# A change to a kernel

A Trainium2 kernel in Tile. Each change is traced through the code before it is run; then its result is given, and at the end why.

## The inputs

The reference program's inputs, by name, type and shape:

~~~text
x: float32 [32, 128, 64, 64]
L0_conv_kernels: float32 [4, 128, 128, 3, 3]
L0_conv_fc_w: float32 [4, 128]
L0_conv_fc_b: float32 [4]
L1_attn_w_down: float32 [16, 128]
L1_attn_b_down: float32 [16]
L1_attn_in_proj_w: float32 [48, 16]
L1_attn_in_proj_b: float32 [48]
L1_attn_out_proj_w: float32 [16, 16]
L1_attn_out_proj_b: float32 [16]
L1_attn_w_up: float32 [128, 16]
L1_attn_b_up: float32 [128]
L1_attn_gate: float32 [1]
L1_attn_ln_gamma: float32 [128]
L1_attn_ln_beta: float32 [128]
L1_ffn_W: float32 [128, 128]
L1_ffn_V: float32 [128, 128]
L1_ffn_gamma: float32 [128]
L1_ffn_beta: float32 [128]
~~~

## The kernel

This version passes the check below. Parts that the changes do not touch are left out, as marked.

~~~python
from contextlib import ExitStack
import concourse.bass as bass
import concourse.tile as tile
from concourse import mybir
from concourse.masks import make_identity
from concourse._compat import with_exitstack
F32 = mybir.dt.float32
AF = mybir.ActivationFunctionType
ALU = mybir.AluOpType
AX = mybir.AxisListType
P = 128
EPS = 1e-5
H = W = 64
T = H * W
BLK = 512
NBLK = T // BLK
NK = 4
NH = 4
HD = 4
DK = NH * HD
WIN = 144
HALF = WIN // 2
NWG = 7
GT = NWG * WIN
GH = GT // 2
CH = 128
SUB = 16
NR = 20
# ... lines 29 to 60 left out
):
    nc = tc.nc
    NB = x.shape[0]
# ... lines 64 to 66 left out
    ctx.enter_context(nc.allow_non_contiguous_dma(reason="small weights laid out once"))
    const = ctx.enter_context(tc.tile_pool(name="const", bufs=1))
    dram = ctx.enter_context(tc.tile_pool(name="dram", bufs=1, space=bass.MemoryType.DRAM))
    x2_d = dram.tile([NB, P, T], F32, name="x2_d")
    z_d = dram.tile([NB, P, T], F32, name="z_d")
# ... lines 72 to 108 left out
    fWT = const.tile([P, P], F32, name="fWT")
    nc.sync.dma_start(fWT, ffn_WT)
    fVT = const.tile([P, P], F32, name="fVT")
# ... lines 112 to 114 left out
    bdr = const.tile([P, DK], F32, name="bdr")
    nc.sync.dma_start(bdr, b_down.partition_broadcast(P))
    ipr = const.tile([P, 3 * DK], F32, name="ipr")
    nc.sync.dma_start(ipr, in_proj_b.partition_broadcast(P))
    ipT = const.tile([DK, 3 * DK], F32, name="ipT")
    nc.sync.dma_start(ipT, in_projT)
    okf = const.tile([P, 1], F32, name="okf")
    oki = const.tile([P, 1], mybir.dt.int32, name="oki")
    with tc.tile_pool(name="sb1", bufs=1) as sb1, tc.tile_pool(
        name="ps1", bufs=1, space=bass.MemoryType.PSUM
    ) as ps1:
# ... lines 126 to 136 left out
        nc.vector.tensor_reduce(xmax, xm, axis=AX.X, op=ALU.max)
# ... lines 138 to 142 left out
        nc.vector.scalar_tensor_tensor(qk, r_ps, xmax, ipr, ALU.mult, ALU.add)
        pr_ = sb1.tile([P, NH, HD], F32, name="pr_")
# ... lines 145 to 147 left out
        sm = sb1.tile([P, NH], F32, name="sm")
        nc.vector.tensor_reduce(sm, pr_, axis=AX.X, op=ALU.add)
        smx = sb1.tile([P, 1], F32, name="smx")
        nc.vector.tensor_reduce(smx, sm, axis=AX.X, op=ALU.max)
        nc.vector.tensor_scalar(okf, smx, 60.0 / HD**-0.5, None, ALU.is_le)
        nc.vector.tensor_copy(oki, okf)
    okv = const.tile([P, 1], mybir.dt.int32, name="okv")
    with tc.tile_pool(name="sb2", bufs=1) as sb2, tc.tile_pool(
        name="ps2", bufs=1, space=bass.MemoryType.PSUM
    ) as ps2:
# ... lines 158 to 162 left out
        nc.vector.tensor_reduce(vr, va_, axis=AX.X, op=ALU.add)
        vt_ = ps2.tile([P, P], F32, name="vt_")
        nc.tensor.transpose(vt_, vr.to_broadcast([P, P]), ident)
        vm = sb2.tile([P, 1], F32, name="vm")
        nc.vector.tensor_reduce(vm, vt_, axis=AX.X, op=ALU.max)
# ... lines 168 to 174 stand in the diff
            keep = pa.enter_context(tc.tile_pool(name="keep", bufs=1))
            big = pa.enter_context(tc.tile_pool(name="big", bufs=2))
            one = pa.enter_context(tc.tile_pool(name="one", bufs=1))
            two = pa.enter_context(tc.tile_pool(name="two", bufs=2))
            sml = pa.enter_context(tc.tile_pool(name="sml", bufs=2))
            p_sc = pa.enter_context(tc.tile_pool(name="p_sc", bufs=1, space=bass.MemoryType.PSUM))
            p_nm = pa.enter_context(tc.tile_pool(name="p_nm", bufs=2, space=bass.MemoryType.PSUM))
            p_1 = pa.enter_context(tc.tile_pool(name="p_1", bufs=1, space=bass.MemoryType.PSUM))
            def sc_tile():
                return p_sc.tile([P, 4, BLK], F32, name="sc")
            def nm_tile():
                return p_nm.tile([P, BLK], F32, name="nm")
            def kept(shape, name, fill=None):
                t = keep.tile(shape, F32, name=name)
                if fill is not None:
# ... lines 190 to 192 left out
            for i, n in enumerate(("wqB", "wkB", "wvB")):
                t = kept([P, P], n, 0.0)
                for g in range(NQ):
                    r = slice(16 * g, 16 * g + 16)
                    nc.sync.dma_start(t[r, r], in_projT[:, i * DK : (i + 1) * DK])
                wqkv.append(t)
# ... lines 199 to 202 left out
            for g in range(NQ):
                r = slice(16 * g, 16 * g + 16)
# ... lines 205 to 210 left out
            mqk = kept([P, 2 * NH], "mqk")
            nc.vector.tensor_reduce(
                mqk, memb.rearrange("p (q g) -> p g q", q=4), axis=AX.X, op=ALU.add
            )
            m16 = kept([P, 8], "m16")
            nc.vector.tensor_reduce(
                m16, ident.rearrange("p (g k) -> p g k", k=16), axis=AX.X, op=ALU.add
            )
            mvt = kept([P, 2, 2, 2, NH, HD], "mvt")
            for q1 in range(2):
                for u in range(2):
                    nc.vector.tensor_copy(
                        mvt[:, q1, :, u],
                        m16.rearrange("p (b h o) -> p b h o", b=2, o=1).to_broadcast([P, 2, NH, HD]),
                    )
            VEf = kept([P, NWG * NQ * NH * NR + 32 - NR], "VE", 0.0)
            VE = VEf[:, 0 : NWG * NQ * NH * NR].rearrange("p (w h o) -> p w h o", h=NH, o=NR)
            VTf = kept([P, NWG * NQ * NR + 32 - NR], "VT", 0.0)
            VT = VTf[:, 0 : NWG * NQ * NR].rearrange("p (w o) -> p w o", o=NR)
            for h in range(NH):
# ... lines 231 to 248 left out
            nc.vector.tensor_reduce(aw[:, DK:NR], bv, axis=AX.X, op=ALU.add)
# ... lines 250 to 255 left out
            wps = nm_tile()
            wmn = kept([P, 1], "wmn")
            for q in range(4):
                r = slice(32 * q, 32 * q + NR)
                nc.tensor.matmul(wps[r, 0:P], aw, wuT, start=True, stop=True)
                nc.vector.tensor_reduce(wmn[r], wps[r, 0:P], axis=AX.X, op=ALU.add)
                nc.vector.tensor_scalar_mul(wmn[r], wmn[r], 1.0 / P)
                nc.vector.tensor_scalar(
                    wc[r], wps[r, 0:P], wmn[r], ghalf[r], ALU.subtract, ALU.mult
                )
            gbp = nm_tile()
# ... lines 267 to 273 left out
            nc.vector.tensor_reduce(
                r4,
                ident.rearrange("p (q r) -> p r q", q=4)[:, 0:2],
                axis=AX.X,
                op=ALU.add,
# ... lines 279 to 283 left out
            s4 = kept([P, NH], "s4")
            nc.vector.tensor_reduce(
                s4,
                ident.rearrange("p (q r) -> p r q", q=4)[:, NR : NR + NH],
                axis=AX.X,
                op=ALU.add,
            )
            nc.vector.tensor_copy(
                spr[:, 0:DK].rearrange("p (h f) -> p h f", f=HD),
                s4.rearrange("p (h o) -> p h o", o=1).to_broadcast([P, NH, HD]),
            )
            nc.vector.tensor_copy(spr[:, DK:NR], s4)
            gx = kept([P, H + 2, W + 2], "gx", 0.0)
            base = [HALF * (q // 2) + 2 * GT * (q % 2) for q in range(4)]
            nc.scalar.preload_act_table_set("natural_log_exp_and_others")
            def inv_dev(dst, var, t, pool):
                l = pool.tile([P, t], F32, name=f"rl{t}")
                nc.scalar.activation(l, var, AF.Ln, bias=eps)
                y = pool.tile([P, t], F32, name=f"ry{t}")
                nc.scalar.activation(y, l, AF.Exp, scale=-0.5)
                nc.vector.tensor_mul(l, y, y)
# ... lines 305 to 312 stand in the diff
                        nc.tensor.matmul(
                            var[32 * c : 32 * c + 32, 0:UNIT],
                            avg[:, 32 - r : 64 - r],
                            sq[:, s],
                            start=(r == 0),
                            stop=(r == 1),
# ... lines 319 to 324 stand in the diff
                        nc.tensor.matmul(
                            ps[:, c, UNIT * r : UNIT * (r + 1)],
                            row[32 * c : 32 * c + 32, r],
                            rs[32 * c : 32 * c + 32],
                            start=True,
# ... lines 330 to 343 stand in the diff
                    nc.tensor.matmul(ps, cen, src[:, s], start=True, stop=True)
                    nc.scalar.activation(
# ... lines 346 to 382 stand in the diff
                nc.vector.tensor_add(co, lg_ps[:, 0:NK], fcb)
                nc.scalar.activation(co, co, AF.Exp, scale=-1.0)
                nc.vector.tensor_scalar(co, co, 1e30, 1.0, ALU.min, ALU.add)
                nc.vector.reciprocal(co, co)
                nc.scalar.activation(co, co, AF.Exp)
                cs = sml.tile([P, 1], F32, name="cs")
                nc.vector.tensor_reduce(cs, co, axis=AX.X, op=ALU.add)
                nc.vector.reciprocal(cs, cs)
                nc.vector.tensor_scalar(co, co, cs, gr, ALU.mult, ALU.mult)
                wb = one.tile([P, 9, P], F32, name="wb")
                nc.vector.tensor_scalar_mul(wb, kT[:, 0], co[:, 0:1])
                for k in range(1, NK):
# ... lines 395 to 403 stand in the diff
                    for t in range(9):
                        di, dj = t // 3, t % 3
                        nc.tensor.matmul(
                            ps,
                            wb[:, t, :],
                            gx[:, 8 * i + di : 8 * i + di + 8, dj : dj + W],
# ... lines 410 to 416 stand in the diff
                        gm,
                        gx[:, 1 + 8 * i : 9 + 8 * i, 1 : W + 1],
# ... lines 419 to 434 stand in the diff
                    for q in range(4):
                        o = base[q] + k * GH
                        nc.tensor.matmul(
                            ps[32 * q : 32 * q + 32, k, 0:GH],
                            wd,
                            zt[:, o : o + GH],
                            start=True,
                            stop=True,
                        )
# ... lines 444 to 450 stand in the diff
                    xb.rearrange("p (u m j) -> p m u j", u=2, j=16),
                )
                gf = gt[:, 0].rearrange("p m d -> p (m d)")
                qs = one.tile([P, GT], F32, name="qs")
                ks = one.tile([P, GT], F32, name="ks")
                ps = sc_tile()
                for i, wt in enumerate((wqB, wkB)):
                    for c in range(2):
                        n = 32 - c
                        nc.tensor.matmul(
                            ps[:, 2 * i + c, 0 : 16 * n],
                            wt,
                            gf[:, BLK * c : BLK * c + 16 * n],
# ... lines 464 to 467 left out
                nc.scalar.activation(
                    qs.rearrange("p (m d r) -> p m d r", m=NWG, r=9),
                    pf[:, 0:GT].rearrange("p (m r d) -> p m d r", m=NWG, r=9),
                    AF.Identity,
# ... lines 472 to 479 stand in the diff
                        [P, NWG, 8, DK]
                    ),
                )
                kt = one.tile([P, 2, NWG, NH, 16], F32, name="kt")
                for u in range(2):
                    for h in range(NH):
                        nc.gpsimd.tensor_scalar_mul(
                            kt[:, u, :, h, :],
                            ks.rearrange("p (m t) -> p m t", t=WIN)[:, :, P:WIN],
                            mqk[:, NH * u + h : NH * u + h + 1],
                        )
                ps = sc_tile()
                for m in range(NWG):
                    nc.tensor.matmul(
                        ps[:, m // 4, P * (m % 4) : P * (m % 4 + 1)],
                        gf[:, WIN * m : WIN * m + P],
# ... lines 496 to 499 left out
                for m in range(NWG):
                    nc.tensor.matmul(
                        ps[:, 2 + m // 4, P * (m % 4) : P * (m % 4 + 1)],
                        gtt[:, m].rearrange("p g k -> p (g k)"),
# ... lines 504 to 508 left out
                nc.scalar.copy(
                    VEv,
                    pf[:, 0 : NWG * P].rearrange("p (w h f) -> p w h f", h=NH, f=HD),
                )
                nc.vector.tensor_mul(
                    VT.rearrange("p (m g) o -> p m g o", g=NQ)[:, :, :, 0:DK],
                    pf[:, 2 * BLK : 2 * BLK + NWG * P].rearrange("p (m g o) -> p m g o", g=NQ, o=DK),
                    mvt.rearrange("p a b u h f -> p (a b u) (h f)")
# ... lines 517 to 525 stand in the diff
                    o = slice(WIN * (s % 3), WIN * (s % 3 + 1))
                    for h in range(2):
                        for q in range(4):
                            v = NR * (NH * (NQ * m + 2 * q + u) + 2 * hp + h)
                            nc.tensor.matmul(
                                ap[32 * q : 32 * q + 32, o],
                                VEf[:, v : v + 32],
                                ex[:, q, h, :],
                                start=(hp == 0 and h == 0),
                                stop=(hp == 1 and h == 1),
                            )
                    if hp == 0:
                        for q in range(4):
                            v = NR * (NQ * m + 2 * q + u)
                            nc.tensor.matmul(
                                ap[32 * q : 32 * q + 32, o],
                                VTf[:, v : v + 32],
                                ext[:, q // 2, :],
                                start=False,
                                stop=False,
                            )
                    elif s % 3 == 2 or s == 2 * NWG - 1:
# ... lines 548 to 554 stand in the diff
                    qe = two.tile([P, NH, WIN], F32, name="qe")
                    for h in range(NH):
                        nc.gpsimd.tensor_scalar_mul(
                            qe[:, h, :], qs[:, o : o + WIN], mqk[:, NH * u + h : NH * u + h + 1]
                        )
                    for hp in range(2):
                        ps = sc_tile()
                        for q in range(4):
                            r = slice(32 * q, 32 * q + 32)
                            nc.tensor.matmul(
                                ps[:, q, 0 : 2 * WIN],
                                ks[r, o : o + P],
                                qe[r, 2 * hp : 2 * hp + 2, :],
# ... lines 568 to 570 left out
                        if hp == 0:
                            for q in range(4):
                                r = slice(32 * q, 32 * q + 32)
                                t = 64 * (q % 2)
                                nc.tensor.matmul(
                                    ps[t : t + 64, q, 2 * WIN : 3 * WIN],
                                    kt[r, u, m],
                                    qs[r, o : o + WIN],
                                    start=True,
                                    stop=True,
                                )
                        if held is not None:
                            weighted(*held)
                        if hp == 0 and s % 3 == 0:
                            ap = p_1.tile([P, BLK], F32, name="av")
                        ex = exs[:, hp]
                        nc.scalar.activation(
                            ex.rearrange("p q h t -> p q (h t)"),
                            ps[:, :, 0 : 2 * WIN],
                            AF.Exp,
                            scale=HD**-0.5,
                        )
                        if hp == 0:
                            ext = one.tile([P, 2, WIN], F32, name="ext")
                            for i in range(2):
                                nc.scalar.activation(
                                    ext[64 * i : 64 * i + 64],
                                    ps[64 * i : 64 * i + 64, i::2, 2 * WIN : 3 * WIN],
                                    AF.Exp,
# ... lines 600 to 640 stand in the diff
                        r = slice(32 * q, 32 * q + NR)
                        nc.tensor.matmul(ps[:, q, 0:GH], wc[r], av[r, c], start=True, stop=True)
                    zs = zt[:, 0 : 4 * GT].rearrange("p (a t) -> p a t", a=2)[:, :, c]
                    nc.vector.scalar_tensor_tensor(
                        zs, ps[:, 0:2, 0:GH], gbc, zs, ALU.add, ALU.add
                    )
                    zs = zt[:, HALF : HALF + 4 * GT].rearrange("p (a t) -> p a t", a=2)[:, :, c]
                    if k < 3:
                        nc.vector.tensor_add(zs, zs, ps[:, 2:4, 0:GH])
                    else:
# ... lines 651 to 723 stand in the diff
            NG5 = NH * (HD + 1)
            avg = keep.tile([P, 2 * P], F32, name="avg")
            nc.vector.memset(avg, 0.0)
            nc.vector.memset(avg[:, P : P + 1], 1.0 / P)
            row = keep.tile([P, NBLK, P], F32, name="row")
            nc.vector.tensor_copy(
                row, ident[:, 0:NBLK].rearrange("p (i o) -> p i o", o=1).to_broadcast([P, NBLK, P])
# ... lines 731 to 745 left out
            for q in range(4):
# ... lines 747 to 749 left out
                for u in range(2):
                    r = slice(32 * q + 16 * u, 32 * q + 16 * u + 16)
# ... lines 752 to 758 left out
            nc.vector.tensor_reduce(
                five,
                ident.rearrange("p (h f) -> p h f", f=32)[:, :, HD],
                axis=AX.X,
                op=ALU.add,
            )
            nc.vector.tensor_add(bk, bk, five)
            aw = keep.tile([DK, NH, HD + 1], F32, name="aw")
            nc.sync.dma_start(aw[:, :, 0:HD], out_proj_w.rearrange("e (h f) -> e h f", f=HD))
            bv = keep.tile([DK, NH, HD], F32, name="bv")
# ... lines 769 to 772 left out
            nc.vector.tensor_reduce(aw[:, :, HD], bv, axis=AX.X, op=ALU.add)
# ... lines 774 to 779 left out
            with tc.tile_pool(name="ps0", bufs=1, space=bass.MemoryType.PSUM) as ps0:
# ... lines 781 to 785 left out
            big = pa.enter_context(tc.tile_pool(name="big", bufs=2))
            one = pa.enter_context(tc.tile_pool(name="one", bufs=1))
            wrk = pa.enter_context(tc.tile_pool(name="wrk", bufs=2))
            sml = pa.enter_context(tc.tile_pool(name="sml", bufs=3))
# ... lines 790 to 792 left out
            gx = keep.tile([P, H + 2, W + 2], F32, name="gx")
# ... lines 794 to 797 left out
            for i in range(2):
                va = keep.tile([HALF, 2 * NWG, NH, 32], F32, name=f"va{i}")
# ... lines 800 to 806 left out
                return p_av.tile([P, BLK], F32, name="av")
            def norm(src, dst):
                var = av_tile()
                for i in range(NBLK):
# ... lines 811 to 813 left out
                    sq = wrk.tile([P, BLK], F32, name="sq")
# ... lines 815 to 819 left out
                rs = wrk.tile([P, BLK], F32, name="rs")
# ... lines 821 to 823 left out
            def spread(rs, i):
                ps = mm_tile()
                nc.tensor.matmul(ps, row[:, i, :], rs, start=True, stop=True)
                return ps
            def front(b):
                xt = big.tile([P, T], F32, name="xt")
# ... lines 830 to 832 left out
                st = sml.tile([P, NBLK, 6], F32, name="st")
# ... lines 834 to 839 left out
                gm = sml.tile([P, 1], F32, name="gm")
# ... lines 841 to 870 left out
                wb = one.tile([P, 9, P], F32, name="wb")
# ... lines 872 to 889 left out
                zt = big.tile([P, T + 8], F32, name="zt")
                nc.gpsimd.memset(zt[:, T:], 0.0)
                rs = norm(xt, zt)
# ... lines 893 to 897 left out
            def attention(zt):
                base = [HALF * (q // 2) + 2 * GT * (q % 2) for q in range(4)]
                xb = one.tile([P, 2 * GT], F32, name="xb")
# ... lines 901 to 920 left out
                for g in range(8):
# ... lines 922 to 926 left out
                    qs = wrk.tile([P, GT], F32, name="qs")
                    ks = wrk.tile([P, 2, GH], F32, name="ks")
                    for wt in (wq, wk):
# ... lines 930 to 934 left out
                        if wt is wq:
                            for c in range(2):
                                nc.scalar.activation(
# ... lines 938 to 940 left out
                                    bias=bq,
# ... lines 942 to 944 left out
                    va = vas[g % 2]
# ... lines 946 to 960 left out
                    for m in range(nw):
                        o = m * WIN
                        for pr in range(2):
# ... lines 964 to 974 left out
                            nc.vector.tensor_reduce(
# ... lines 976 to 979 left out
                                axis=AX.X,
# ... lines 981 to 994 left out
                    av = wrk.tile([P, GT], F32, name="avs")
                    for m0 in range(0, nw, 3):
                        ms = range(m0, min(m0 + 3, nw))
                        ap = av_tile()
                        for m in ms:
                            o = m * WIN
                            for pr in range(2):
# ... lines 1002 to 1012 left out
                                ex = sml.tile([HALF, 2, 2 * WIN], F32, name="ex")
# ... lines 1014 to 1016 left out
                                for j in range(2):
                                    h = 2 * pr + j
                                    for c in range(2):
                                        nc.tensor.matmul(
                                            ap[32 * h : 32 * h + 32, (m - m0) * WIN : (m - m0 + 1) * WIN],
                                            va[:, 2 * m + c, h, :],
                                            ex[:, j, c * WIN : (c + 1) * WIN],
# ... lines 1024 to 1026 left out
                        n = len(ms) * WIN
                        nc.scalar.copy(av[:, m0 * WIN : m0 * WIN + n], ap[:, 0:n])
                    n = nt // 8
                    ps = sc_tile()
                    tp = ps.rearrange("p a b -> p (a b)").rearrange("p (i h f) -> p i h f", h=NH, f=32)
                    for i in range(8):
                        nc.tensor.transpose(
                            tp[:n, i].rearrange("p h f -> p (h f)"), av[:, i * n : (i + 1) * n], ident
                        )
                    rd = sml.tile([P, 8, NH, 1], F32, name="rd")
                    nc.vector.reciprocal(rd[:n], tp[:n, :, :, HD : HD + 1])
                    on = sml.tile([P, 8, NH, HD + 1], F32, name="on")
                    nc.vector.tensor_mul(
                        on[:n], tp[:n, :, :, 0 : HD + 1], rd[:n].to_broadcast([n, 8, NH, HD + 1])
# ... lines 1041 to 1048 left out
                    oc = one.tile([NG5, GT], F32, name="oc")
                    nc.scalar.copy(
                        oc[:, 0:nt].rearrange("p (a b) -> p a b", a=2), ps[:NG5, :, 0 : 4 * n]
                    )
                    if t0 == 0:
                        nc.vector.tensor_scalar_mul(oc[:, 0:HALF], oc[:, 0:HALF], 2.0)
                    if t0 == 3 * GT:
                        nc.vector.tensor_scalar_mul(oc[:, GT - HALF : GT], oc[:, GT - HALF : GT], 2.0)
                    for i in range(2):
# ... lines 1058 to 1065 left out
                        s = slice(t0 + 4 * n * i, t0 + 4 * n * (i + 1))
                        if q < 2:
                            nc.vector.scalar_tensor_tensor(
                                zt[:, s], ps[:, 0 : 4 * n], gb, zt[:, s], ALU.add, ALU.add
# ... lines 1070 to 1072 left out
                nc.vector.tensor_scalar_add(zt[:, 4 * GT : T], zt[:, 4 * GT : T], gb)
            def tail(b, xt, zt):
                rs = norm(zt, zt)
                for i in range(NBLK):
                    s = slice(i * BLK, (i + 1) * BLK)
                    ps = spread(rs, i)
                    nc.vector.scalar_tensor_tensor(zt[:, s], zt[:, s], gam, ps, ALU.mult, ALU.mult)
# ... lines 1080 to 1093 stand in the diff
                nxt = front(b + 1) if b + 1 < NB else None
                attention(cur[1])
                tail(b, *cur)
                cur = nxt
    with tc.If(small > 0) as arm:
        images()
    with arm.Else():
        images_by_shift()
# ... lines 1102 to 1108 stand in the diff
    nc.vector.tensor_mul(shf, bmv[:, 0:1], scl)
    nc.vector.tensor_sub(shf, fb, shf)
    def by_runs():
        with ExitStack() as pb:
            zp = pb.enter_context(tc.tile_pool(name="zp", bufs=NSTR + 1))
            xp = pb.enter_context(tc.tile_pool(name="xp", bufs=2))
            hp = pb.enter_context(tc.tile_pool(name="hp", bufs=2))
            kp = pb.enter_context(tc.tile_pool(name="kp", bufs=1))
            p_v = pb.enter_context(tc.tile_pool(name="p_v", bufs=2, space=bass.MemoryType.PSUM))
            NG = NB // NI
            zs = {}
            def load(g):
                if g < NG:
                    zs[g] = zp.tile([P, NI, NRUN, RUN], F32, name="zr")
                    for i in range(NI):
                        nc.sync.dma_start(
                            zs[g][:, i].rearrange("p c r -> p (c r)"), z_d[g * NI + i]
                        )
            for g in range(NSTR + 1):
                load(g)
            def stream(j):
                yw = []
                for i in range(2):
                    y = kp.tile([P, NI, NRUN], F32, name=f"yw{j}_{i}")
                    nc.vector.memset(y, 0.0)
                    yw.append(y)
                for g in range(j, NG, NSTR):
                    zt = zs[g]
                    for r in range(RUN - WARM, RUN):
                        y, z = yw[r % 2][:, :, 1:], zt[:, :, 0 : NRUN - 1, r]
                        if r == RUN - WARM:
                            nc.scalar.activation(y, z, AF.Sigmoid, bias=shf, scale=scl)
                        else:
                            h = hp.tile([P, NI, NRUN], F32, name=f"h{j}")
# ... lines 1143 to 1146 left out
                            nc.vector.scalar_tensor_tensor(
                                h[:, :, 1:], z, scl, ps[:, :, 1:], ALU.mult, ALU.add
                            )
                            nc.scalar.activation(y, h[:, :, 1:], AF.Sigmoid, bias=shf)
                        yield
                    prev = yw[(RUN - 1) % 2]
                    for r in range(RUN):
                        h = hp.tile([P, NI, NRUN], F32, name=f"h{j}")
                        ps = p_v.tile([P, NI, NRUN], F32, name=f"v{j}")
                        nc.tensor.matmul(ps, fVT, prev, start=True, stop=True)
                        nc.vector.scalar_tensor_tensor(
                            h, zt[:, :, :, r], scl, ps, ALU.mult, ALU.add
                        )
                        prev = zt[:, :, :, r]
                        nc.scalar.activation(prev, h, AF.Sigmoid, bias=shf)
                        yield
# ... lines 1163 to 1169 left out
            step = 0
# ... lines 1171 to 1178 left out
    def by_steps():
        with ExitStack() as pb:
# ... lines 1181 to 1187 left out
            def load(k):
                s = slice(k * CH, (k + 1) * CH)
                zk = io.tile([P, NB, CH], F32, name="zk")
                nc.sync.dma_start(zk, z_d[:, :, s].rearrange("b c t -> c b t"))
                xk = io.tile([P, NB, CH], F32, name="xk")
                nc.sync.dma_start(xk, x2_d[:, :, s].rearrange("b c t -> c b t"))
                return zk, xk
# ... lines 1195 to 1230 left out
def kernel(**inputs):
# ... lines 1232 to 1261 left out
    for name, v in given.items():
        v = _np.ascontiguousarray(v)
        arrays[f"in_{name}_dram"] = v
        args.append(
            nc.dram_tensor(
# ... lines 1267 to 1269 left out
    for i, (shape, dtype) in enumerate(_OUTS):
        dt = _mybir.dt.from_np(_np.dtype(dtype))
        args.append(nc.dram_tensor(f"out_{i}_dram", shape, dt, kind="ExternalOutput").ap())
# ... lines 1273 to 1276 left out
~~~

## The check

Each version is built for the chip and then run in the instruction-level simulator with its race detector on. The run must end, and the outputs must be finite and agree with the reference within bounds. A version can fail by a data race, a semaphore race, a deadlock, NaN or inf, wrong values, a read of memory that it has not written, or a refusal by the build. The simulator fills memory that was never written with NaN and refuses most reads of bytes that still belong to an earlier tile. Tile gives a tile its slot at its first write; tiles of one tag take their slots in the order in which the code first writes them, while other ready work may be reordered; a deadlock over slots is found when the kernel is built.

## Change 1, to the kernel above

~~~diff
--- before.py
+++ after.py
@@ -168,7 +168,7 @@
         nc.vector.tensor_scalar(vm, vm, 1.2, None, ALU.is_le)
         nc.vector.tensor_copy(okv, vm)
     contr = nc.values_load(okv[0:1, 0:1], min_val=0, max_val=1)
-    bnst = const.tile([P, NB * NBLK, 6], F32, name="bnst")
+    bnmv = const.tile([P, NB, 2], F32, name="bnmv")
     small = nc.values_load(oki[0:1, 0:1], min_val=0, max_val=1)
     def images():
         with ExitStack() as pa:
@@ -305,8 +305,8 @@
                 nc.vector.scalar_tensor_tensor(l, var, EPS, l, ALU.add, ALU.mult)
                 nc.vector.tensor_scalar(l, l, -0.5, 1.5, ALU.mult, ALU.add)
                 nc.vector.tensor_mul(dst, y, l)
-            def spread_dev(sq, tag):
-                var = p_1.tile([P, BLK], F32, name=tag)
+            def deviations(sq):
+                var = p_1.tile([P, BLK], F32, name="va")
                 for r in range(2):
                     for c in range(4):
                         s = slice(BLK * c + UNIT * r, BLK * c + UNIT * (r + 1))
@@ -319,6 +319,8 @@
                         )
                 rs = two.tile([P, UNIT], F32, name="rs")
                 inv_dev(rs, var[:, 0:UNIT], UNIT, one)
+                return rs
+            def spread(rs):
                 ps = sc_tile()
                 for r in range(2):
                     for c in range(4):
@@ -330,14 +332,10 @@
                             stop=True,
                         )
                 return ps.rearrange("p c t -> p (c t)")
-            def squares(late):
-                if not late:
-                    return one.tile([P, 4 * BLK], F32, name="sq")
-                return one.tile([P, 2, 4, 2, WIN], F32, name="ex")
-            def flat(t):
-                return t if len(t.shape) == 2 else t.rearrange("p a q h t -> p (a q h t)")[:, 0 : 4 * BLK]
-            def centre(src, dst, h, late):
-                sq = flat(squares(late))
+            def part(h):
+                return slice(4 * BLK * h, 4 * BLK * (h + 1))
+            def centre(src, dst, h, tag):
+                sq = one.tile([P, 4 * BLK], F32, name=tag)
                 for i in range(4 * h, 4 * h + 4):
                     s = slice(i * BLK, (i + 1) * BLK)
                     ps = nm_tile()
@@ -346,37 +344,43 @@
                         sq[:, (i - 4 * h) * BLK : (i - 4 * h + 1) * BLK], ps, AF.Square
                     )
                     nc.vector.tensor_copy(dst[:, s], ps)
-                    yield 1
+                    yield 0.86, 0.8 if i % 4 < 3 else 1.2
                 return sq
             def load(b):
+                while b and ("conv", b - 1) not in done:
+                    yield
                 for i in range(4):
                     nc.sync.dma_start(
                         gx[:, 1 + 16 * i : 17 + 16 * i, 1 : W + 1], x[b, :, 16 * i : 16 * i + 16, :]
                     )
+                yield 0, 12
                 st = sml.tile([P, NBLK, 6], F32, name="st")
                 for i in range(NBLK):
                     nc.vector.bn_stats(st[:, i, :], gx[:, 1 + 8 * i : 9 + 8 * i, 1 : W + 1])
                 mv = sml.tile([P, 2], F32, name="mv")
                 nc.vector.bn_aggr(mv, st.rearrange("p i s -> p (i s)"))
+                yield 0, 6
                 gm_ps = nm_tile()
                 nc.tensor.matmul(gm_ps[:, 0:1], grp, mv[:, 0:1], start=True, stop=True)
                 gm = sml.tile([P, 1], F32, name="gm")
                 nc.vector.tensor_copy(gm, gm_ps[:, 0:1])
-                yield 1
-                nc.gpsimd.tensor_scalar(
-                    gx[:, 1 : H + 1, 1 : W + 1], gx[:, 1 : H + 1, 1 : W + 1], gm, None, ALU.subtract
-                )
+                ngm = sml.tile([P, 1], F32, name="ngm")
+                nc.vector.tensor_scalar_mul(ngm, gm, -1.0)
+                for i in range(4):
+                    g = gx[:, 1 + 16 * i : 17 + 16 * i, 1 : W + 1]
+                    nc.scalar.activation(g, g, AF.Identity, bias=ngm)
                 dev = sml.tile([P, 1], F32, name="dev")
                 nc.vector.tensor_sub(dev, mv[:, 0:1], gm)
                 cv = sml.tile([P, 1], F32, name="cv")
                 nc.vector.scalar_tensor_tensor(cv, dev, dev, mv[:, 1:2], ALU.mult, ALU.add)
                 gv_ps = nm_tile()
+                yield 0.1, 1.0
                 nc.tensor.matmul(gv_ps[:, 0:1], grp, cv, start=True, stop=True)
                 gr = sml.tile([P, 1], F32, name="gr")
                 inv_dev(gr, gv_ps[:, 0:1], 1, sml)
                 pl = one.tile([P, P], F32, name="pl")
                 nc.vector.tensor_scalar_mul(pl, dev.to_broadcast([P, P]), gr)
-                yield 1
+                yield 0.1, 2.5
                 lg_ps = nm_tile()
                 nc.tensor.matmul(lg_ps[:, 0:NK], pl, fcwT, start=True, stop=True)
                 co = sml.tile([P, NK], F32, name="co")
@@ -395,9 +399,12 @@
                     nc.vector.scalar_tensor_tensor(
                         wb, kT[:, k], co[:, k : k + 1], wb, ALU.mult, ALU.add
                     )
-                yield 1
-                return wb, gm
-            def conv(wb, gm):
+                yield 0.1, 7.0
+                done["load", b] = wb, gm
+            def conv(b):
+                while ("load", b) not in done or (b > 1 and ("x2", b - 2) not in done):
+                    yield
+                wb, gm = done["load", b]
                 xt = big.tile([P, T], F32, name="xt")
                 for i in range(NBLK):
                     ps = nm_tile()
@@ -410,7 +417,8 @@
                             start=(t == 0),
                             stop=(t == 8),
                         )
-                        yield 1
+                        if t < 8:
+                            yield 0.86, 0
                     nc.vector.scalar_tensor_tensor(
                         xt[:, i * BLK : (i + 1) * BLK].rearrange("p (h w) -> p h w", w=W),
                         ps.rearrange("p (h w) -> p h w", w=W),
@@ -419,16 +427,26 @@
                         ALU.add,
                         ALU.add,
                     )
-                return xt
-            def project(xt):
+                    yield 0.86, 0
+                done["conv", b] = xt
+            def project(b):
+                while ("conv", b) not in done or (b > 1 and ("tail", b - 2) not in done):
+                    yield
+                yield 0, 1.0
+                xt = done["conv", b]
                 zt = big.tile([P, T + 8], F32, name="zt")
                 nc.gpsimd.memset(zt[:, T:], 0.0)
-                for h in range(2):
-                    sq = yield from centre(xt, zt, h, False)
-                    ps = spread_dev(sq, "va")
-                    s = slice(4 * BLK * h, 4 * BLK * (h + 1))
-                    nc.vector.tensor_mul(zt[:, s], zt[:, s], ps)
-                    yield 1
+                sq = yield from centre(xt, zt, 0, "sq")
+                rs = deviations(sq)
+                yield 0.9, 0
+                sq = yield from centre(xt, zt, 1, "sq")
+                ps = spread(rs)
+                nc.vector.tensor_mul(zt[:, part(0)], zt[:, part(0)], ps)
+                rs = deviations(sq)
+                yield 2.0, 4.5
+                ps = spread(rs)
+                nc.vector.tensor_mul(zt[:, part(1)], zt[:, part(1)], ps)
+                yield 1.1, 2.6
                 xb = two.tile([P, 2 * GT], F32, name="w8")
                 ps = sc_tile()
                 for k in range(4):
@@ -444,7 +462,9 @@
                 nc.scalar.activation(
                     xb.rearrange("p (k t) -> p k t", k=4), ps[:, :, 0:GH], AF.Identity, bias=bd
                 )
-                yield 1
+                yield 3.4, 4.8
+                while b and ("sets", b - 1) not in done:
+                    yield
                 gt = one.tile([P, 2, 9 * NWG, DK], F32, name="gt")
                 nc.vector.transpose(
                     gt.rearrange("p c m d -> p m c d"),
@@ -472,8 +492,8 @@
                     bias=bqB,
                 )
                 nc.scalar.activation(ks, pf[:, 2 * BLK : 2 * BLK + GT], AF.Identity, bias=bkB)
-                yield 1
-                gtt = one.tile([P, NWG, 8, 16], F32, name="gtt")
+                yield 3.4, 2.6
+                gtt = xb[:, 0 : NWG * P].rearrange("p (m g k) -> p m g k", m=NWG, g=8)
                 nc.gpsimd.tensor_copy(
                     gtt,
                     gf.rearrange("p (m r d) -> p m r d", r=9, d=DK)[:, :, 8:9].to_broadcast(
@@ -517,9 +537,12 @@
                     .rearrange("p (m g) o -> p m g o", m=1)
                     .to_broadcast([P, NWG, NQ, DK]),
                 )
-                yield 1
-                return zt, qs, ks, kt
-            def attend(zt, qs, ks, kt):
+                yield 4.6, 2.0
+                done["proj", b] = zt, qs, ks, kt
+            def attend(b):
+                while ("proj", b) not in done:
+                    yield
+                zt, qs, ks, kt = done["proj", b]
                 av = two.tile([P, 2 * GT], F32, name="w8")
                 def weighted(s, ap, hp, ex, ext):
                     u, m = s // NWG, s % NWG
@@ -548,7 +571,7 @@
                         c = slice(WIN * (s - s % 3), WIN * (s + 1))
                         nc.vector.tensor_copy(av[:, c], ap[:, 0 : WIN * (s % 3 + 1)])
                 held = None
-                exs = squares(True)
+                exs = one.tile([P, 2, 4, 2, WIN], F32, name="ex")
                 for s in range(2 * NWG):
                     u, m = s // NWG, s % NWG
                     o = m * WIN
@@ -600,41 +623,53 @@
                                     scale=HD**-0.5,
                                 )
                         held = (s, ap, hp, ex, ext)
-                        yield 1
+                        yield (1.3, 1.8) if hp == 0 else (1.3, 0.8)
+                    if s == NWG:
+                        done["sums", b, 0] = av, zt
                 weighted(*held)
-                yield 1
-                cd = one.tile([P, GT // 4], F32, name="cd")
+                yield 0.5, 0
+                done["sums", b, 1] = av, zt
+                done["sets", b] = True
+            def divide(b, u):
+                while ("sums", b, u) not in done or (u and ("div", b, 0) not in done):
+                    yield
+                yield 0, 0.8
+                av, zt = done["sums", b, u]
+                t = slice(GT * u, GT * (u + 1))
+                cd = two.tile([P, GT // 8], F32, name="cd")
                 for q in range(4):
                     nc.sync.dma_start(
                         cd[32 * q : 32 * q + 32],
-                        av[32 * q + DK : 32 * q + NR].rearrange("h (c t) -> h c t", c=8),
+                        av[32 * q + DK : 32 * q + NR, t].rearrange("h (c t) -> h c t", c=8),
                     )
                 nc.vector.reciprocal(cd, cd)
                 for q in range(4):
                     nc.sync.dma_start(
-                        av[32 * q + NR : 32 * q + NR + NH].rearrange("h (c t) -> h c t", c=8),
+                        av[32 * q + NR : 32 * q + NR + NH, t].rearrange("h (c t) -> h c t", c=8),
                         cd[32 * q : 32 * q + 32],
                     )
-                yield 1
+                yield 0, 11.0
                 ps = sc_tile()
-                for c in range(4):
+                for c in range(2):
                     for q in range(4):
                         r = slice(32 * q, 32 * q + NR + NH)
+                        o = GT * u + GH * c
                         nc.tensor.matmul(
                             ps[32 * q : 32 * q + 32, c, 0:GH],
                             spr[r],
-                            av[r, GH * c : GH * (c + 1)],
+                            av[r, o : o + GH],
                             start=True,
                             stop=True,
                         )
-                av4 = av.rearrange("p (c t) -> p c t", c=4)
-                nc.vector.tensor_mul(av4, av4, ps[:, :, 0:GH])
-                nc.vector.tensor_scalar_mul(av[0:32, 0:HALF], av[0:32, 0:HALF], 2.0)
-                nc.vector.tensor_scalar_mul(
-                    av[32:64, 2 * GT - HALF :], av[32:64, 2 * GT - HALF :], 2.0
-                )
-                yield 1
-                for k in range(4):
+                av2 = av[:, t].rearrange("p (c t) -> p c t", c=2)
+                nc.vector.tensor_mul(av2, av2, ps[:, 0:2, 0:GH])
+                if u == 0:
+                    nc.vector.tensor_scalar_mul(av[0:32, 0:HALF], av[0:32, 0:HALF], 2.0)
+                else:
+                    e = slice(2 * GT - HALF, 2 * GT)
+                    nc.vector.tensor_scalar_mul(av[32:64, e], av[32:64, e], 2.0)
+                yield 1.8, 1.7
+                for k in (2 * u, 2 * u + 1):
                     ps = sc_tile()
                     c = slice(GH * k, GH * (k + 1))
                     for q in range(4):
@@ -651,73 +686,88 @@
                         nc.vector.tensor_add(zs[:, 0], zs[:, 0], ps[:, 2, 0:GH])
                         n = GH - WIN
                         nc.vector.tensor_add(zs[:, 1, 0:n], zs[:, 1, 0:n], ps[:, 3, 0:n])
-                    yield 1
+                    yield 0.9, 2.6
+                done["div", b, u] = True
+            def tail(b):
+                while ("div", b, 1) not in done:
+                    yield
+                xt, zt = done["conv", b], done["proj", b][0]
                 nc.vector.tensor_scalar_add(zt[:, 4 * GT : T], zt[:, 4 * GT : T], gbc)
-            def tail(b, xt, zt):
-                for h in range(2):
-                    s = slice(4 * BLK * h, 4 * BLK * (h + 1))
-                    sq = flat(squares(True))
-                    nc.scalar.activation(sq, zt[:, s], AF.Square)
-                    ps = spread_dev(sq, "av")
+                def squares(h):
+                    sq = one.tile([P, 4 * BLK], F32, name="sq3")
+                    nc.scalar.activation(sq, zt[:, part(h)], AF.Square)
+                    return sq
+                def second(h, rs):
+                    ps = spread(rs)
+                    s = part(h)
                     nc.vector.scalar_tensor_tensor(zt[:, s], zt[:, s], gam, ps, ALU.mult, ALU.mult)
                     nc.vector.scalar_tensor_tensor(xt[:, s], zt[:, s], bet, xt[:, s], ALU.add, ALU.add)
                     nc.sync.dma_start(x2_d[b, :, s], xt[:, s])
-                    yield 1
-                for h in range(2):
-                    s = slice(4 * BLK * h, 4 * BLK * (h + 1))
-                    sq = yield from centre(xt, zt, h, True)
-                    ps = spread_dev(sq, "av")
-                    nc.vector.tensor_mul(zt[:, s], zt[:, s], ps)
-                    yield 1
-                for i in range(NBLK):
-                    s = slice(i * BLK, (i + 1) * BLK)
-                    ps = nm_tile()
-                    nc.tensor.matmul(ps, fWT, zt[:, s], start=True, stop=True)
-                    nc.vector.bn_stats(bnst[:, b * NBLK + i, :], ps)
-                    nc.scalar.copy(zt[:, s], ps)
-                    if i % 4 == 3:
-                        h = i // 4
-                        s = slice(4 * BLK * h, 4 * BLK * (h + 1))
-                        nc.sync.dma_start(z_d[b, :, s], zt[:, s])
-                    yield 1
-            def run(g):
-                while True:
+                def last(h, st):
+                    for i in range(4 * h, 4 * h + 4):
+                        s = slice(i * BLK, (i + 1) * BLK)
+                        ps = nm_tile()
+                        nc.tensor.matmul(ps, fWT, zt[:, s], start=True, stop=True)
+                        nc.vector.bn_stats(st[:, i, :], ps)
+                        nc.scalar.copy(zt[:, s], ps)
+                        yield 0.86, 0.8
+                    nc.sync.dma_start(z_d[b, :, part(h)], zt[:, part(h)])
+                sq = squares(0)
+                yield 0, 2.2
+                rs0 = deviations(sq)
+                sq = squares(1)
+                yield 0.9, 3.4
+                second(0, rs0)
+                rs1 = deviations(sq)
+                yield 2.0, 5.2
+                sq = yield from centre(xt, zt, 0, "sq3")
+                second(1, rs1)
+                rs0 = deviations(sq)
+                yield 2.0, 5.2
+                sq = yield from centre(xt, zt, 1, "sq3")
+                done["x2", b] = True
+                ps = spread(rs0)
+                nc.vector.tensor_mul(zt[:, part(0)], zt[:, part(0)], ps)
+                rs1 = deviations(sq)
+                yield 2.0, 3.0
+                st = sml.tile([P, NBLK, 6], F32, name="st3")
+                yield from last(0, st)
+                ps = spread(rs1)
+                nc.vector.tensor_mul(zt[:, part(1)], zt[:, part(1)], ps)
+                yield 1.1, 2.6
+                yield from last(1, st)
+                nc.vector.bn_aggr(bnmv[:, b, :], st.rearrange("p i s -> p (i s)"))
+                done["tail", b] = True
+            done = {}
+            pa.enter_context(tc.manual_schedule())
+            jobs = []
+            for b in range(NB):
+                for stage, g in enumerate(
+                    (tail(b), divide(b, 0), divide(b, 1), attend(b), project(b), load(b), conv(b))
+                ):
+                    jobs.append([min(stage, 5) if stage < 6 else 100, b, g, 0.0])
+            now = 0.0
+            while jobs:
+                went = False
+                near = jobs[0][1] + 3
+                for job in sorted(
+                    (j for j in jobs if j[1] <= near and j[3] <= now), key=lambda j: (j[0] == 100, j[1], j[0])
+                ):
                     try:
-                        next(g)
-                    except StopIteration as e:
-                        return e.value
-            def merge(*stages):
-                left = {i: g for i, (g, _) in enumerate(stages)}
-                due = [0.0] * len(stages)
-                got = [None] * len(stages)
-                while left:
-                    for i, (_, n) in enumerate(stages):
-                        due[i] += n
-                        while i in left and due[i] >= 1:
-                            due[i] -= 1
-                            try:
-                                next(left[i])
-                            except StopIteration as e:
-                                got[i] = e.value
-                                del left[i]
-                return got
-            def nothing():
-                return None
-                yield
-            pa.enter_context(tc.manual_schedule())
-            NSET = 2 * 2 * NWG
-            xt = run(conv(*run(load(0))))
-            at = run(project(xt))
-            wg = run(load(1)) if NB > 1 else None
-            for b in range(NB):
-                more = b + 1 < NB
-                nxt, _ = merge((conv(*wg) if more else nothing(), 72 / NSET), (attend(*at), 1))
-                wg, nat, _ = merge(
-                    (load(b + 2) if b + 2 < NB else nothing(), 0.5),
-                    (project(nxt) if more else nothing(), 1),
-                    (tail(b, xt, at[0]), 1),
-                )
-                xt, at = nxt, nat
+                        took = next(job[2])
+                    except StopIteration:
+                        jobs.remove(job)
+                        went = True
+                        break
+                    if took is not None:
+                        now += took[0]
+                        job[3] = now + took[1]
+                        went = True
+                        break
+                if not went:
+                    later = [j[3] for j in jobs if j[3] > now]
+                    assert later, "no step can be taken"
+                    now = min(later)
     def images_by_shift():
         with ExitStack() as pa:
             keep = pa.enter_context(tc.tile_pool(name="keep", bufs=1))
@@ -1080,14 +1130,16 @@
                     nc.vector.scalar_tensor_tensor(xt[:, s], zt[:, s], bet, xt[:, s], ALU.add, ALU.add)
                 nc.sync.dma_start(x2_d[b], xt)
                 rs = norm(xt, zt)
+                st3 = sml.tile([P, NBLK, 6], F32, name="st3")
                 for i in range(NBLK):
                     s = slice(i * BLK, (i + 1) * BLK)
                     ps = spread(rs, i)
                     nc.vector.tensor_mul(zt[:, s], zt[:, s], ps)
                     wp = mm_tile()
                     nc.tensor.matmul(wp, fWT, zt[:, s], start=True, stop=True)
-                    nc.vector.bn_stats(bnst[:, b * NBLK + i, :], wp)
+                    nc.vector.bn_stats(st3[:, i, :], wp)
                     nc.scalar.copy(zt[:, s], wp)
+                nc.vector.bn_aggr(bnmv[:, b, :], st3.rearrange("p i s -> p (i s)"))
                 nc.sync.dma_start(z_d[b], zt[:, 0:T])
             cur = front(0)
             for b in range(NB):
@@ -1102,7 +1154,16 @@
     scl = const.tile([P, 1], F32, name="scl")
     shf = const.tile([P, 1], F32, name="shf")
     bmv = const.tile([P, 2], F32, name="bmv")
-    nc.vector.bn_aggr(bmv, bnst.rearrange("p i s -> p (i s)"))
+    bms = const.tile([P, 6], F32, name="bms")
+    bma = const.tile([P, NB], F32, name="bma")
+    nc.vector.tensor_copy(bma, bnmv[:, :, 0])
+    nc.vector.bn_stats(bms, bma)
+    nc.vector.bn_aggr(bmv, bms)
+    bva = const.tile([P, 1], F32, name="bva")
+    nc.vector.tensor_reduce(bva, bnmv[:, :, 1], axis=AX.X, op=ALU.add)
+    nc.vector.scalar_tensor_tensor(
+        bmv[:, 1:2], bva, 1.0 / NB, bmv[:, 1:2], ALU.mult, ALU.add
+    )
     nc.scalar.activation(scl, bmv[:, 1:2], AF.Sqrt, bias=eps)
     nc.vector.reciprocal(scl, scl)
     nc.vector.tensor_mul(scl, scl, fg)
~~~

### Trace

1. Hunks in order.
- `bnst` becomes `bnmv` [P, NB, 2] in `const`.
- `spread_dev` splits into `deviations` (PSUM tag "va") and `spread` ("sc").
- `squares`/`flat` go. `centre` takes a tag, so "sq" and "sq3" are separate from "ex".
- `load`: gates added, centring moved to ScalarE with `ngm`.
- `conv`: gates, results in `done`.
- `project`: deferred halves, a gate on "sets", `gtt` becomes a view of `xb`.
- `attend`: publishes `("sums", b, 0)`, `("sums", b, 1)` and "sets".
- `divide(b, u)`: new, works on one half of `av`. `cd` moves to `two` at half width.
- `tail`: reordered, with `st3` and `bn_aggr` per image.
- `merge` is replaced by a timed job loop.
- The shift arm uses `st3`. The final statistics come from `bnmv`.

2. PSUM count. `sc` takes 4 banks, `nm` 2 banks, "va" and "av" 1 each, which makes 8. Does any `sc` tile stay open over a yield? `spread` returns `ps`, and each caller multiplies by it before yielding. `attend` reads `ps` with its Exp activations before its yield. `divide` uses each `ps` before yielding. None stays open.

3. The `nm` tag. `conv` keeps one tile open over eight yields, while `centre` or `last` opens one at a time and evacuates it within the step. Could two `conv` generators be open together? Jobs of stage 100 are sorted by b, and a conv in progress yields a delay of 0, so the lower b always goes first. At most two tiles are live, for two slots taken from a free pool.

4. `xt` and `zt`, two slots each. `conv(b)` waits for `("x2", b - 2)`, which is set after `centre(xt, zt, 1, "sq3")`, the last reader of `xt`. `project(b)` waits for `("tail", b - 2)`, set after the last DMA of `zt`. Both gates cover the old readers.

5. "ex", `qs`, `ks`, `kt`, `gt`. `project(b)` stops at `while b and ("sets", b - 1) not in done` before writing `gt`. `attend(b)` starts after "proj". With one slot each, the old readers come earlier in the code.

6. `gtt` in `xb`. Its 896 columns fit into 2016. The transpose of `xb` into `gt` is emitted earlier, and both accesses name one tile, so the write after read is tracked. Nothing reads the old `xb` values afterwards.

7. "w8", two slots. `xb`(0) is in slot 0, `av`(0) in slot 1, `xb`(1) in slot 0. `av`(1) needs slot 1, so `divide(0, 1)` must be emitted before the copy at s = 3 of `attend(1)`. From "sets", `divide(0, 1)` needs roughly 20 units, and `project(1)` plus six steps of `attend(1)` take more. Image 0 also sorts first. No cycle is visible.

8. SBUF. "sq3" adds 8192 bytes, `gtt` frees 3584, `cd` stays at 1008, `st3` adds 384, and `bnst` frees 192·NB less 8·NB. Many allocations are left out, so the total cannot be formed.

9. Now `divide(b, 0)`: are all its `av` columns written when it runs? It takes `t = slice(GT * u, GT * (u + 1))`, so for u = 0 columns 0 to 1007, which are sets s = 0 to 6 of WIN = 144. Set 6 occupies columns 864 to 1007.

10. Who writes those columns? Only `nc.vector.tensor_copy(av[:, c], ap[:, 0 : WIN * (s % 3 + 1)])`, under `elif s % 3 == 2 or s == 2 * NWG - 1` with hp = 1, with `c = slice(WIN * (s - s % 3), WIN * (s + 1))`.
- s = 2 writes 0:432.
- s = 5 writes 432:864.
- s = 8 writes 864:1296.
- s = 11 writes 1296:1728, and s = 13 writes 1728:2016.

Set 6 therefore arrives with the copy of s = 8.

11. When is the copy of s = 8 emitted? `weighted` runs one step late through `held`. (8, hp 0) is handled at s = 8, hp 1, and (8, hp 1) at s = 9, hp 0. The copy therefore stands in step s = 9, hp 0.

12. When does `divide(b, 0)` start? `if s == NWG: done["sums", b, 0] = av, zt` follows the hp loop of s = 7. It executes when the generator is resumed, and that same resume goes on through s = 8, hp 0, where the held item is (7, hp 1). As 7 % 3 = 1, there is no copy. `attend` yields (1.3, 1.8), so its next step, s = 8 hp 1, is at least 1.8 away, and s = 9 hp 0 comes later still.

13. `divide(0, 0)` has stage 1 against 3 for `attend(0)`. It passes its gate and yields (0, 0.8). At +0.8, or after one conv step at +0.86, it resumes and issues the DMA of `av[32 * q + DK : 32 * q + NR, t]` into `cd`. Could the job loop delay it past s = 9? Only `tail(0)` sorts before it, and that job is gated on `("div", 0, 1)`. The read is emitted before s = 8 hp 1.

14. Does dependency tracking repair this? It orders accesses by the order in the code. The copy of s = 8 comes after the DMA and becomes a write after read, so it waits for the DMA. The DMA sees only the writes of 0:864.

15. What is read? For image 0, `av` is the second "w8" tile, in a slot not used by `xb`(0). Columns 864 to 1007 of the sum rows have no writer. They hold the NaN fill, or bytes of an earlier tile in that memory. `nc.vector.reciprocal(cd, cd)` consumes them next.

16. Later effects. The copy of s = 8 lands within the 11.0 delay and overwrites rows 20 to 23 of those columns, so the reciprocals sent there are lost. The normalisation of set 6 would be wrong even with a finite fill. The unwritten read comes first.

17. The rest. The `bnmv` arithmetic is the mean of the per-image means, their variance, and the mean of the per-image variances, which is right for equal counts. `ngm` is written before its use as a bias.

18. Weighing. The premature publication of half 0 is fixed by the printed loop and holds on every schedule. The space sum and the "w8" timing are only possible faults. The forecast is a read of never-written `av` columns by the first DMA of `divide(0, 0)`. NaN in `cd` is the same event seen one instruction later.

Verdict before the run: it reads memory that it has not written, or goes out of bounds (chance of passing: 4 in 100).

### Result

The version read memory that it had not written, or went out of bounds.

~~~text
RuntimeError: Attempt to read data for sbuf tensor w8_774 (id: 108) accessed memory that's partially uninitialized
~~~

## Trying a fix

Steps 10 to 15 found it: `w8_774` is likely `av`, named "w8", and the partially uninitialized columns are 864 to 1007. Half 0 must be published after the s = 8 copy, emitted at s = 9, hp 0; moving the flag keeps the split division.

~~~diff
--- before.py
+++ after.py
@@ -625,5 +625,5 @@
                         held = (s, ap, hp, ex, ext)
                         yield (1.3, 1.8) if hp == 0 else (1.3, 0.8)
-                    if s == NWG:
+                    if s == NWG + 2:
                         done["sums", b, 0] = av, zt
                 weighted(*held)
~~~

After the hp loop of s = 9, the copies of s = 2, 5 and 8 cover columns 0 to 1295, so `divide(b, 0)` finds all 1008 written, and later copies start at 1296. No storage is added. Half 0 finishes about two sets later; the delays in the job loop still seem to leave room. Wrong values hidden until now are the smaller risk. Chance of passing: 85 in 100.

The patched version passed the check.

The pass confirms that every read column of half 0 is written first and that the two "w8" slots suffice; the patched version was not run on a chip. The patch cures the fault but gives up two sets of overlap. "Half 0 must be published after the s = 8 copy" holds only while groups follow `s % 3`; ending a group at set 6 is another place to mend.

## Why change 1 failed

The rule: Tile makes a read wait for the writes that stand earlier in the code, not for those that come later. `done` orders the emission of the jobs, so its flag has to follow the last write of what it publishes. Before the change the division stood in `attend` itself, behind the final `weighted(*held)`, and so behind every copy into `av`.

A chip would be harmed: by the code's own order, the reciprocals of set 6 are formed from stale bytes, and the late copy then overwrites their rows, so set 6 is scaled by what that copy leaves in rows 20 to 23 of each group (not run).

The trace in hindsight. Steps 10 to 13 decided it, and they hold: the flag set after s = 7, against a copy emitted two sets later. The pass of the patched version settles, for the simulator, the "w8" slots of step 7 and the space that step 8 could not total because allocations were left out. Step 7 goes wrong at "`av`(1) needs slot 1": slots come from a free pool, as step 3 says of its own tag, and the last printed use of `xb`(1), through `gtt`, stands before `done["proj", 1]`, so `av`(1) can take the slot of `xb`(1) even while `av`(0) is live. Its "roughly 20 units" was an estimate, and the patch starts `divide(0, 0)` later than that step assumed. The lost reciprocals of step 16 have the same cause and are absent from the patched version: the first copy into `av` after the publication starts at column 1296, and only `divide` writes 0:1008 from there on.

To carry over. When a consumer is moved to start on half of a buffer, check where the producer's write groups end against that half's boundary, and that the group which covers its last columns, with any one-step delay, is emitted before the flag is set.
